# Attention phase: V storage recast as three rotating half-buffers, a larger ring of probability tiles, and a new schedule for the V projection and the wo slab load

A Trainium2 kernel in raw Bass for eight cores, reviewed for correctness before it was run.

## The reference

~~~python
import numpy as np
import jax
import jax.numpy as jnp
def _softmax(x, axis=-1):
    return jax.nn.softmax(x, axis=axis)
def _gelu(x):
    return jax.nn.gelu(x, approximate=True)
def _silu(x):
    return jax.nn.silu(x)
def _sigmoid(x):
    return jax.nn.sigmoid(x)
def _layernorm(x, axis=-1, eps=1e-5):
    m = jnp.mean(x, axis=axis, keepdims=True)
    v = jnp.var(x, axis=axis, keepdims=True)
    return (x - m) / jnp.sqrt(v + eps)
def _scatter_add(tgt, idx, src, axis=0):
    return tgt.at[idx].add(src)
def _segment_sum(src, seg, n):
    return jax.ops.segment_sum(src, seg, n)
kernel_name = 'mk_seq_postln_d1_jaxref_2048_d8f579'
def setup_inputs(seed: int = 0):
    np.random.seed(seed)
    _w = jnp.asarray
    def _L0_attn_setup():
        import jax, jax.numpy as jnp
        import numpy as np
        import math
        DIM = 2048
        NH = 16
        Q_RANK = 1536
        KV_RANK = 512
        D_NOPE = 128
        D_ROPE = 64
        D_V = 128
        EPS = 1e-06
        B, S = (2, 2048)
        THETA = 10000.0
        def _rms_norm(x, w):
            return x * jax.lax.rsqrt(jnp.mean(x * x, axis=-1, keepdims=True) + EPS) * w
        def _rope_cos_sin(seq_len, d):
            inv_freq = 1.0 / THETA ** (jnp.arange(0, d, 2, dtype=jnp.float32) / d)
            t = jnp.arange(seq_len, dtype=jnp.float32)
            freqs = jnp.outer(t, inv_freq)
            return (jnp.cos(freqs), jnp.sin(freqs))
        def _apply_rope(x, cos, sin):
            x1 = x[..., 0::2]
            x2 = x[..., 1::2]
            c = cos[None, :, None, :]
            s = sin[None, :, None, :]
            o1 = x1 * c - x2 * s
            o2 = x1 * s + x2 * c
            return jnp.stack([o1, o2], axis=-1).reshape(x.shape)
        if __name__ == '__main__':
            inp = setup_inputs()
            y = jax.jit(reference)(**inp)
            print(y.shape, y.dtype)
        key = jax.random.key(seed)
        ks = jax.random.split(key, 10)
        sd = 0.02
        return {'x': jax.random.normal(ks[0], (B, S, DIM), dtype=jnp.float32), 'wq_down': jax.random.normal(ks[1], (Q_RANK, DIM), dtype=jnp.float32) * sd, 'wq_up': jax.random.normal(ks[2], (NH * D_NOPE, Q_RANK), dtype=jnp.float32) * sd, 'wq_rope': jax.random.normal(ks[3], (NH * D_ROPE, Q_RANK), dtype=jnp.float32) * sd, 'q_norm_w': jnp.ones((Q_RANK,), dtype=jnp.float32), 'wkv_down': jax.random.normal(ks[4], (KV_RANK, DIM), dtype=jnp.float32) * sd, 'kv_norm_w': jnp.ones((KV_RANK,), dtype=jnp.float32), 'wkv_up': jax.random.normal(ks[5], (NH * (D_NOPE + D_V), KV_RANK), dtype=jnp.float32) * sd, 'wk_rope': jax.random.normal(ks[6], (D_ROPE, DIM), dtype=jnp.float32) * sd, 'wo': jax.random.normal(ks[7], (DIM, NH * D_V), dtype=jnp.float32) * sd}
    _L0_attn_in = _L0_attn_setup()
    def _L0_ffn_setup():
        import jax, jax.numpy as jnp
        import numpy as np
        HIDDEN = 2048
        INTER = 8192
        MOE_INTER = 1024
        N_ROUTED = 8
        NUM_LOCAL = 8
        TOP_K = 2
        B, S = (4, 2048)
        def _mlp(x, gw, uw, dw):
            g = x @ gw.T
            u = x @ uw.T
            return g * jax.nn.sigmoid(g) * u @ dw.T
        key = jax.random.key(seed)
        ks = jax.random.split(key, 8)
        std = 0.02
        return {'hidden_states': jax.random.normal(ks[0], (B, S, HIDDEN), jnp.float32), 'router_weight': jax.random.normal(ks[1], (N_ROUTED, HIDDEN), jnp.float32) * std, 'sh_gate': jax.random.normal(ks[2], (INTER, HIDDEN), jnp.float32) * std, 'sh_up': jax.random.normal(ks[3], (INTER, HIDDEN), jnp.float32) * std, 'sh_down': jax.random.normal(ks[4], (HIDDEN, INTER), jnp.float32) * std, 'r_gate': jax.random.normal(ks[5], (MOE_INTER, HIDDEN), jnp.float32) * std, 'r_up': jax.random.normal(ks[6], (MOE_INTER, HIDDEN), jnp.float32) * std, 'r_down': jax.random.normal(ks[7], (HIDDEN, MOE_INTER), jnp.float32) * std}
    _L0_ffn_in = _L0_ffn_setup()
    _d = {
        "L0_attn_x": _L0_attn_in["x"],
        "L0_attn_wq_down": _L0_attn_in["wq_down"],
        "L0_attn_wq_up": _L0_attn_in["wq_up"],
        "L0_attn_wq_rope": _L0_attn_in["wq_rope"],
        "L0_attn_q_norm_w": _L0_attn_in["q_norm_w"],
        "L0_attn_wkv_down": _L0_attn_in["wkv_down"],
        "L0_attn_kv_norm_w": _L0_attn_in["kv_norm_w"],
        "L0_attn_wkv_up": _L0_attn_in["wkv_up"],
        "L0_attn_wk_rope": _L0_attn_in["wk_rope"],
        "L0_attn_wo": _L0_attn_in["wo"],
        "L0_ffn_router_weight": _L0_ffn_in["router_weight"],
        "L0_ffn_sh_gate": _L0_ffn_in["sh_gate"],
        "L0_ffn_sh_up": _L0_ffn_in["sh_up"],
        "L0_ffn_sh_down": _L0_ffn_in["sh_down"],
        "L0_ffn_r_gate": _L0_ffn_in["r_gate"],
        "L0_ffn_r_up": _L0_ffn_in["r_up"],
        "L0_ffn_r_down": _L0_ffn_in["r_down"],
    }
    _x0 = _d["L0_attn_x"]
    _d["L0_attn_x"] = jax.random.normal(jax.random.fold_in(jax.random.key(seed), 1), (2, 4096, 2048), dtype=_x0.dtype)
    del _x0
    return _d
def reference(L0_attn_x, L0_attn_wq_down, L0_attn_wq_up, L0_attn_wq_rope, L0_attn_q_norm_w, L0_attn_wkv_down, L0_attn_kv_norm_w, L0_attn_wkv_up, L0_attn_wk_rope, L0_attn_wo, L0_ffn_router_weight, L0_ffn_sh_gate, L0_ffn_sh_up, L0_ffn_sh_down, L0_ffn_r_gate, L0_ffn_r_up, L0_ffn_r_down):
    def _L0_attn_ref(x, wq_down, wq_up, wq_rope, q_norm_w, wkv_down, kv_norm_w, wkv_up, wk_rope, wo):
        import jax, jax.numpy as jnp
        import numpy as np
        import math
        DIM = 2048
        NH = 16
        Q_RANK = 1536
        KV_RANK = 512
        D_NOPE = 128
        D_ROPE = 64
        D_V = 128
        EPS = 1e-06
        B, S = (2, 2048)
        THETA = 10000.0
        def _rms_norm(x, w):
            return x * jax.lax.rsqrt(jnp.mean(x * x, axis=-1, keepdims=True) + EPS) * w
        def _rope_cos_sin(seq_len, d):
            inv_freq = 1.0 / THETA ** (jnp.arange(0, d, 2, dtype=jnp.float32) / d)
            t = jnp.arange(seq_len, dtype=jnp.float32)
            freqs = jnp.outer(t, inv_freq)
            return (jnp.cos(freqs), jnp.sin(freqs))
        def _apply_rope(x, cos, sin):
            x1 = x[..., 0::2]
            x2 = x[..., 1::2]
            c = cos[None, :, None, :]
            s = sin[None, :, None, :]
            o1 = x1 * c - x2 * s
            o2 = x1 * s + x2 * c
            return jnp.stack([o1, o2], axis=-1).reshape(x.shape)
        if __name__ == '__main__':
            inp = setup_inputs()
            y = jax.jit(reference)(**inp)
            print(y.shape, y.dtype)
        bs, seq_len, _ = x.shape
        q_c = _rms_norm(x @ wq_down.T, q_norm_w)
        q_nope = (q_c @ wq_up.T).reshape(bs, seq_len, NH, D_NOPE)
        q_pe = (q_c @ wq_rope.T).reshape(bs, seq_len, NH, D_ROPE)
        kv_c = _rms_norm(x @ wkv_down.T, kv_norm_w)
        kv_up = (kv_c @ wkv_up.T).reshape(bs, seq_len, NH, D_NOPE + D_V)
        k_nope = kv_up[..., :D_NOPE]
        v = kv_up[..., D_NOPE:]
        k_rope_shared = (x @ wk_rope.T).reshape(bs, seq_len, 1, D_ROPE)
        cos, sin = _rope_cos_sin(seq_len, D_ROPE)
        q_pe = _apply_rope(q_pe, cos, sin)
        k_rope_shared = _apply_rope(k_rope_shared, cos, sin)
        k_rope = jnp.broadcast_to(k_rope_shared, (bs, seq_len, NH, D_ROPE))
        q = jnp.concatenate([q_nope, q_pe], axis=-1)
        k = jnp.concatenate([k_nope, k_rope], axis=-1)
        scale = 1.0 / math.sqrt(D_NOPE + D_ROPE)
        scores = jnp.einsum('bqhd,bkhd->bhqk', q, k) * scale
        causal = jnp.tril(jnp.ones((seq_len, seq_len), dtype=bool))
        scores = jnp.where(causal[None, None], scores, -jnp.inf)
        probs = jax.nn.softmax(scores.astype(jnp.float32), axis=-1).astype(q.dtype)
        out = jnp.einsum('bhqk,bkhd->bqhd', probs, v)
        out = out.reshape(bs, seq_len, NH * D_V)
        return out @ wo.T
    def _L0_ffn_ref(hidden_states, router_weight, sh_gate, sh_up, sh_down, r_gate, r_up, r_down):
        import jax, jax.numpy as jnp
        import numpy as np
        HIDDEN = 2048
        INTER = 8192
        MOE_INTER = 1024
        N_ROUTED = 8
        NUM_LOCAL = 8
        TOP_K = 2
        B, S = (4, 2048)
        def _mlp(x, gw, uw, dw):
            g = x @ gw.T
            u = x @ uw.T
            return g * jax.nn.sigmoid(g) * u @ dw.T
        Bsz, Seq, H = hidden_states.shape
        x = hidden_states.reshape(-1, H)
        logits = x.astype(jnp.float32) @ router_weight.astype(jnp.float32).T
        topk_vals, topk_idx = jax.lax.top_k(logits, TOP_K)
        topk_w = jax.nn.softmax(topk_vals, axis=-1)
        slot_mask = (topk_idx < NUM_LOCAL).astype(topk_w.dtype)
        comb_w = jnp.sum(topk_w * slot_mask, axis=-1).astype(x.dtype)
        shared = _mlp(x, sh_gate, sh_up, sh_down)
        routed = _mlp(x, r_gate, r_up, r_down) * comb_w[:, None]
        return (shared + routed).reshape(Bsz, Seq, H)
    x = L0_attn_x
    x = _layernorm(x + _L0_attn_ref(x, L0_attn_wq_down, L0_attn_wq_up, L0_attn_wq_rope, L0_attn_q_norm_w, L0_attn_wkv_down, L0_attn_kv_norm_w, L0_attn_wkv_up, L0_attn_wk_rope, L0_attn_wo), axis=-1)
    x = _layernorm(x + _L0_ffn_ref(x, L0_ffn_router_weight, L0_ffn_sh_gate, L0_ffn_sh_up, L0_ffn_sh_down, L0_ffn_r_gate, L0_ffn_r_up, L0_ffn_r_down), axis=-1)
    return x
~~~

## The kernel before

This version passed the check below.

Parts that the change does not touch are left out, as marked.

~~~python
import numpy as np
import ml_dtypes
from contextlib import ExitStack
import concourse.bass as bass
import concourse.mybir as mybir
from concourse.bass_utils import run_bass_kernel_spmd
F32 = mybir.dt.float32
BF16 = mybir.dt.bfloat16
AX = mybir.AxisListType.X
AF = mybir.ActivationFunctionType
ALU = mybir.AluOpType
NH, DN, DR, DV = 16, 128, 64, 128
QR, KVR, D = 1536, 512, 2048
S = 4096
TOK = 1024
EPS_RMS, EPS_LN = 1e-6, 1e-5
SCALE = float(1.0 / np.sqrt(DN + DR))
PI = float(np.pi)
LN1E4 = float(np.log(10000.0))
NDC = D // 128
NRC = QR // 128
NKC = KVR // 128
NGI = 72
NGR = NGI // 8
class Sem:
    __slots__ = ("h", "n")
    def __init__(self, nc, st, name):
        self.h = st.enter_context(nc.semaphore(name))
        self.n = 0
    def inc(self, inst, k=1):
        inst.then_inc(self.h, k)
        self.n += k
    def wait(self, eng):
        if self.n:
            eng.wait_ge(self.h, self.n)
class Tokens:
    def __init__(self, nc, st):
        self.nc, self.st = nc, st
        self.held = {}
    def counter(self, name):
        return Sem(self.nc, self.st, name)
    def done(self, sem_, inst, k=1):
        sem_.inc(inst, k)
        return (sem_, sem_.n)
    def need(self, eng, *tokens):
        for tok in tokens:
            if tok is None:
                continue
            key = (id(eng), id(tok[0]))
            if self.held.get(key, 0) < tok[1]:
                self.held[key] = tok[1]
                eng.wait_ge(tok[0].h, tok[1])
def emit_attn(nc, tk, at, PS, kvc, kr, qspn, qspp, wku, msk, OH):
    ten, vec, sca, gps, syn = nc.tensor, nc.vector, nc.scalar, nc.gpsimd, nc.sync
    need, done = tk.need, tk.done
    V2 = [at(f"V2_{i}", [128, 2 * S], BF16, 72 + 16 * i) for i in range(2)]
    NKB = 12
    KB = at("KB", [128, NKB * 512], BF16, 104)
    wkg = [at(f"wkgC{i}", [128, NKC * 512], BF16, 116 + 4 * i)
           for i in range(2)]
    PtB = at("PtB", [128, 32 * 512], BF16, 124)
    PtA = at("PtA", [128, 16 * 512], BF16, 156)
    NP = 10
    P = [at(f"P{i}", [128, 1024], BF16, 172 + 2 * i) for i in range(NP)]
    qn = [at(f"qnC{i}", [128, TOK], BF16, 192 + 2 * i) for i in range(2)]
    qp = [at(f"qpC{i}", [128, TOK], BF16, 196 + 2 * i) for i in range(2)]
    idb = at("idb", [128, 128], BF16, 200)
    mskb = at("mskb", [128, 512], BF16, 200.25)
    nbm = at("nbm", [128, 40], F32, 201.25)
    nm = at("nm", [128, 40], F32, 201.5)
    ssum = at("ssum", [128, 40], F32, 201.75)
    fs = at("fs", [128, 40], F32, 202)
    tot = at("tot", [128, 16], F32, 202.25)
    rt = at("rt", [128, 16], F32, 202.375)
    jnk = at("jnk", [128, 8], F32, 202.5)
    idi = at("idi", [128, 128], F32, 172)
    c_pe, c_act, c_dve, c_pool = (tk.counter(f"a_{e}")
                                  for e in ("pe", "act", "dve", "pool"))
    d_msk = tk.counter("d_msk")
    d_q = [tk.counter(f"d_q{i}") for i in range(2)]
    d_wk = [tk.counter(f"d_wk{i}") for i in range(2)]
    d_tp = [tk.counter(f"d_tp{t}") for t in range(9)]
    def pe(inst):
        return done(c_pe, inst)
    def act(inst):
        return done(c_act, inst)
    def dve(inst):
        return done(c_dve, inst)
    def pool(inst):
        return done(c_pool, inst)
    blocks = []
    for t in range(8, 0, -1):
        for off in range(0, t * 512, 1024):
            blocks.append((t, off, min(1024, t * 512 - off)))
    NB = len(blocks)
    cols_of = {t: [b for b in range(NB) if blocks[b][0] == t]
               for t in range(1, 9)}
    msk_in = done(d_msk, gps.dma_start(mskb[:], msk), 16)
    t = pool(gps.iota(idi[:], [[1, 128]], channel_multiplier=-1,
                      allow_small_or_imprecise_dtypes=True))
    need(vec, t)
    idb_in = dve(vec.tensor_scalar(idb[:], idi[:], 0.0, 1.0, ALU.is_equal,
                                   ALU.mult))
    need(gps, t)
    for i in range(2):
        pool(gps.memset(qp[i][64:128, :], 0.0))
    zero_in = pool(gps.memset(kr[64:128, :], 0.0))
    wku_r = wku.rearrange("(c p) o -> p c o", p=128)
    wk_in, wk_used = {}, {}
    q_in, s_end = {}, {}
    k_in, v_in = {}, {}
    s_free = [None] * 3
    f_free = [None] * 2
    p_free = [None] * NP
    p_held = [0] * NP
    to_turn = []
    pt_in = {}
    pv_used = {}
    o_in = {}
    n_blk = [0]
    def load_wk(g):
        need(gps, wk_used.get(g - 2))
        wk_in[g] = done(d_wk[g % 2], gps.dma_start(
            wkg[g % 2][:].rearrange("p (c o) -> p c o", c=NKC),
            wku_r[:, :, g * 512:(g + 1) * 512]), 16)
    def load_q(h):
        u = h % 2
        need(syn, s_end.get(h - 2))
        done(d_q[u], syn.dma_start(qn[u][:], qspn[h]), 16)
        q_in[h] = done(d_q[u], syn.dma_start(qp[u][0:64, :], qspp[h]), 16)
    def fbank(f):
        return PS[:, 3072 + f * 512:3584 + f * 512]
    def kslot(h, blk):
        n = (h * 8 + 7 - blk) % NKB
        return KB[:, n * 512:(n + 1) * 512]
    def evict(on_act, dst, src, tok):
        if on_act:
            need(sca, tok)
            return act(sca.activation(dst, src, AF.Copy))
        need(vec, tok)
        return dve(vec.tensor_copy(dst, src))
    def k_job(h, j, f, on_act):
        g, hh, blk = h // 2, h % 2, 7 - j
        need(ten, f_free[f], wk_in[g])
        for rc in range(NKC):
            mm = ten.matmul(
                fbank(f), wkg[g % 2][:, rc * 512 + hh * 128:
                                     rc * 512 + hh * 128 + 128],
                kvc[:, rc * S + blk * 512:rc * S + blk * 512 + 512],
                start=(rc == 0), stop=(rc == NKC - 1))
        wk_used[g] = pe(mm)
        f_free[f] = k_in[h] = evict(on_act, kslot(h, blk), fbank(f),
                                    wk_used[g])
    def v_job(g, i, f, on_act):
        need(ten, f_free[f], wk_in[g])
        for kc in (2 * i, 2 * i + 1):
            for rc in range(NKC):
                mm = ten.matmul(
                    fbank(f)[:, (kc % 2) * 256:(kc % 2) * 256 + 256],
                    kvc[:, rc * S + kc * 128:rc * S + kc * 128 + 128],
                    wkg[g % 2][:, rc * 512 + 256:rc * 512 + 512],
                    start=(rc == 0), stop=(rc == NKC - 1))
        wk_used[g] = pe(mm)
        f_free[f] = evict(on_act, V2[g % 2][:, i * 512:(i + 1) * 512],
                          fbank(f), wk_used[g])
        v_in.setdefault(g, {})[on_act] = f_free[f]
    def pv_chunk(h, t0, c):
        Pt = PtA if t0 == 1 else PtB
        lo = max(t0, c + 1) - t0
        if c == 0:
            need(ten, f_free[0], *v_in[h // 2].values(),
                 *(pt_in[(h, t)] for t in range(t0, t0 + 4)))
        for kc in range(4 * c, 4 * c + 4):
            mm = ten.matmul(
                fbank(0)[:, lo * 128:512],
                V2[(h // 2) % 2][:, kc * 256 + (h % 2) * 128:
                                 kc * 256 + (h % 2) * 128 + 128],
                Pt[:, kc * 512 + lo * 128:kc * 512 + 512],
                start=(kc == 0), stop=(kc == 4 * t0 + 11))
        pv_used[(h, t0, c)] = pe(mm)
        if c == t0 + 2:
            o = h * TOK + (t0 - 1) * 128
            f_free[0] = o_in[(h, t0)] = evict(
                False, OH[:, o:o + 512], fbank(0), pv_used[(h, t0, c)])
    def col(a, h, b, e=1):
        o = (h % 2) * NB + b
        return a[:, o:o + e]
    sum_in = {}
    fs_in = {}
    ring_of = {}
    def s_block(h, b):
        t, off, w = blocks[b]
        n = n_blk[0]
        n_blk[0] += 1
        w3, pr = n % 3, n % NP
        assert p_free[pr] is not p_held[pr]
        p_held[pr] = p_free[pr]
        ring_of[(h, b)] = pr
        B = PS[:, w3 * 1024:w3 * 1024 + w]
        q0 = (t - 1) * 128
        if b == 0:
            need(ten, q_in[h], k_in[h], idb_in, zero_in, msk_in)
        need(ten, s_free[w3])
        for so in range(0, w, 512):
            ko = off + so
            diag = ko == (t - 1) * 512
            ten.matmul(B[:, so:so + 512], qn[h % 2][:, q0:q0 + 128],
                       kslot(h, ko // 512), start=True, stop=False)
            mm = ten.matmul(B[:, so:so + 512], qp[h % 2][:, q0:q0 + 128],
                            kr[:, ko:ko + 512], start=False, stop=not diag)
            if diag:
                mm = ten.matmul(B[:, so:so + 512], idb[:], mskb[:],
                                start=False, stop=True)
        s_in = s_end[h] = pe(mm)
        need(vec, s_in)
        m_in = dve(vec.tensor_reduce(col(nbm, h, b), B, axis=AX, op=ALU.max,
                                     negate=True))
        need(vec, m_in)
        if off == 0:
            nm_in = dve(vec.tensor_scalar(col(nm, h, b), col(nbm, h, b),
                                          SCALE, 0.0, ALU.mult, ALU.add))
        else:
            nm_in = dve(vec.tensor_scalar(
                col(nm, h, b), col(nbm, h, b), SCALE, col(nm, h, b - 1),
                ALU.mult, ALU.min))
        need(sca, s_in, nm_in, p_free[pr])
        s_free[w3] = sum_in[(h, b)] = act(sca.activation(
            P[pr][:, 0:w], B, AF.Exp, bias=col(nm, h, b), scale=SCALE,
            accum_out=col(ssum, h, b)))
        bs = cols_of[t]
        if b == bs[-1] and len(bs) > 1:
            fs_in[(h, t)] = act(sca.activation(
                col(fs, h, bs[0], len(bs)), col(nm, h, bs[0], len(bs)),
                AF.Exp, bias=col(nm, h, b), scale=-1.0))
    def finish(h, t):
        bs = cols_of[t]
        o = (h % 2) * 8 + t - 1
        r = rt[:, o:o + 1]
        if len(bs) > 1:
            need(vec, sum_in[(h, bs[-1])], fs_in[(h, t)])
            tt = dve(vec.scalar_tensor_tensor(
                jnk[:, 0:len(bs)], col(fs, h, bs[0], len(bs)), 1.0,
                col(ssum, h, bs[0], len(bs)), ALU.mult, ALU.mult,
                accum_out=tot[:, o:o + 1]))
            need(vec, tt)
            r_in = dve(vec.reciprocal(r, tot[:, o:o + 1]))
        else:
            need(vec, sum_in[(h, bs[0])])
            r_in = dve(vec.reciprocal(r, col(ssum, h, bs[0])))
        for b in bs:
            w = blocks[b][2]
            pr = ring_of[(h, b)]
            need(gps, r_in)
            p_in = pool(gps.tensor_scalar(
                P[pr][:, 0:w], P[pr][:, 0:w], r,
                col(fs, h, b) if len(bs) > 1 else 1.0, ALU.mult, ALU.mult))
            to_turn.append((h, b, pr, p_in))
    def turn_blocks():
        while to_turn:
            h, b, pr, p_in = to_turn[0]
            t, off, w = blocks[b]
            t0 = 1 if t < 5 else 5
            freed = (h - 1, t0, (off + w) // 512 - 1)
            if h > 0 and freed not in pv_used:
                return
            to_turn.pop(0)
            Pt = (PtA if t < 5 else PtB)[:].rearrange("k (c q) -> k c q",
                                                      q=512)
            need(syn, p_in, pv_used.get(freed))
            pt_in[(h, t)] = done(d_tp[t], syn.dma_start(
                Pt[:, off // 128:(off + w) // 128,
                   (t - t0) * 128:(t - t0) * 128 + 128],
                P[pr][:, 0:w].rearrange("q (c k) -> q c k", k=128),
                transpose=True), 16)
            if b == cols_of[t][-1]:
                for i in cols_of[t]:
                    p_free[ring_of[(h, i)]] = pt_in[(h, t)]
    load_q(0)
    load_q(1)
    load_wk(0)
    load_wk(1)
    for j in range(8):
        k_job(0, j, j % 2, j % 2 == 0)
    for i in range(16):
        v_job(0, i, i % 2, i % 2 == 0)
    for h in range(NH):
        jobs = []
        last = h == NH - 1
        if h > 0:
            sp = 8 if last else 15
            jobs += [(sp * c / 8, pv_chunk, (h - 1, 5, c)) for c in range(8)]
            jobs += [(sp + 1.5 + 1.2 * c, pv_chunk, (h - 1, 1, c))
                     for c in range(4)]
        if not last:
            for j, p in enumerate((3, 7, 10.5, 14, 17, 20, 24.5, 28.5)):
                jobs.append((p, k_job, (h + 1, j, 1, True)))
        g = h // 2 + 1
        if g < NH // 2:
            for i in range(8):
                jobs.append((22 + 1.75 * i, v_job,
                             (g, 8 * (h % 2) + i, 0 if i % 2 else 1,
                              i % 4 == 3)))
        jobs.sort(key=lambda x: x[0])
        unit = 0
        late = []
        for b in range(NB):
            while jobs and jobs[0][0] <= unit:
                _, fn, a = jobs.pop(0)
                fn(*a)
            s_block(h, b)
            t, off, w = blocks[b]
            unit += w // 512
            if late and late[0][0] <= b:
                finish(h, late.pop(0)[1])
            turn_blocks()
            if b == cols_of[t][-1]:
                late.append((b + 2, t))
            if b == 3 and h >= 1 and h + 1 < NH:
                load_q(h + 1)
            if b == 8 and h % 2 == 1 and h // 2 + 2 < NH // 2:
                load_wk(h // 2 + 2)
        for _, fn, a in jobs:
            fn(*a)
        for _, t in late:
            finish(h, t)
        turn_blocks()
        if h == NH - 2:
            yield {"kv_used": wk_used[NH // 2 - 1], "s14": s_end[h],
                   "pv13": pv_used[(h - 1, 1, 3)]}
    for c in range(8):
        pv_chunk(NH - 1, 5, c)
    res = {"pvb": {c: pv_used[(NH - 1, 5, c)] for c in range(8)},
           "ob": o_in[(NH - 1, 5)], "s15": s_end[NH - 1],
           "s_free": s_free, "f_free": f_free}
    yield res
    for c in range(4):
        pv_chunk(NH - 1, 1, c)
    res["pva"] = pv_used[(NH - 1, 1, 3)]
    res["oa"] = o_in[(NH - 1, 1)]
    yield res
def emit_tail(nc, tk, at, PS, xr, wo_, rw, wgu, wdn, out_, OH, attn):
    ten, vec, sca, gps, syn = nc.tensor, nc.vector, nc.scalar, nc.gpsimd, nc.sync
    need, done = tk.need, tk.done
    NT = TOK // 128
    xs = [at(f"xs{i}", [128, D], F32, o) for i, o in
          enumerate((104, 144, 152, 160, 112, 120, 128, 136))]
    x1T = at("x1T", [128, NDC * TOK], BF16, 168)
    W0 = at("W0", [128, 16384], BF16, 0)
    W1 = at("W1", [128, 16384], BF16, 72)
    stg = [at(f"stg{i}", [128, D], BF16, 32 + 4 * i) for i in range(2)]
    rwt = [stg[i][:].bitcast(F32) for i in range(2)]
    gs = [at(f"gs{i}", [128, 512], BF16, 200 + i) for i in range(2)]
    small = at("small", [128, 448], F32, 202.75)
    names = (("stats", 24), ("mv", 2), ("sdv", 1), ("rst", 1), ("nmr", 1),
             ("lg", 8), ("lgh", 8), ("tmk", 8), ("m1", 1), ("m2", 1),
             ("cmb", 1))
    part, o = {}, 0
    for name, k in names:
        part[name] = small[:, o:o + k * NT]
        o += k * NT
    stats, mv, sdv, rst, nmr, lg, lgh, tmk, m1, m2, cmb = (
        part[name] for name, _ in names)
    pg = [PS[:, 2048 + k * 512:2560 + k * 512] for k in range(2)]
    pu = [PS[:, 3072 + k * 512:3584 + k * 512] for k in range(2)]
    pd = [PS[:, k * 512:(k + 1) * 512] for k in range(4)]
    c_pe, c_act, c_dve = (tk.counter(f"c_{e}") for e in ("pe", "act", "dve"))
    d_xs = [tk.counter(f"d_xs{i}") for i in range(NT)]
    d_o = tk.counter("d_o")
    d_wo = [tk.counter(f"d_wo{i}") for i in range(4)]
    d_tr = [tk.counter(f"d_tr{i}") for i in range(2)]
    d_gu = [tk.counter(f"d_gu{i}") for i in range(4)]
    d_wd = [tk.counter(f"d_wd{i}") for i in range(4)]
    d_rw = [tk.counter(f"d_rw{i}") for i in range(2)]
    d_out = tk.counter("d_out")
    def pe(inst):
        return done(c_pe, inst)
    def act(inst):
        return done(c_act, inst)
    def dve(inst):
        return done(c_dve, inst)
    def xtile(i, a=0, b=D):
        return xs[i][:, a:b]
    pd_free = [None] * 4
    n_pd = [0]
    def next_pd():
        k = n_pd[0] % 4
        n_pd[0] += 1
        need(ten, pd_free[k])
        return k
    def row_stats(i, db, after):
        need(vec, after)
        return dve(vec.bn_stats(
            stats[:, i * 24 + db * 6:i * 24 + db * 6 + 6],
            xtile(i, db * 512, db * 512 + 512)))
    def row_norm(i, after):
        need(vec, after)
        t = dve(vec.bn_aggr(mv[:, 2 * i:2 * i + 2],
                            stats[:, i * 24:i * 24 + 24]))
        need(vec, t)
        t = dve(vec.tensor_scalar(sdv[:, i:i + 1], mv[:, 2 * i + 1:2 * i + 2],
                                  1.0, EPS_LN, ALU.mult, ALU.add))
        need(sca, t)
        t = act(sca.activation(sdv[:, i:i + 1], sdv[:, i:i + 1], AF.Sqrt))
        need(vec, t)
        t = dve(vec.reciprocal(rst[:, i:i + 1], sdv[:, i:i + 1]))
        need(vec, t)
        return dve(vec.tensor_scalar(nmr[:, i:i + 1], mv[:, 2 * i:2 * i + 1],
                                     rst[:, i:i + 1], -1.0, ALU.mult, ALU.mult))
    wo_used = [None] * 4
    tr_done = [None] * 2
    x1T_in = [None] * NT
    x1_in = [None] * NT
    x1T3 = x1T[:].rearrange("p (c t) -> p c t", c=NDC)
    def x1_tile(i, after):
        t = row_norm(i, after)
        s = i % 2
        need(vec, tr_done[s])
        t2 = dve(vec.tensor_scalar(stg[s][:], xtile(i), mv[:, 2 * i:2 * i + 1],
                                   rst[:, i:i + 1], ALU.subtract, ALU.mult))
        need(syn, t2)
        tr_done[s] = done(d_tr[s], syn.dma_start(
            x1T3[:, :, i * 128:(i + 1) * 128], stg[s][:], transpose=True), 16)
        x1T_in[i] = tr_done[s]
        need(sca, t, t2)
        x1_in[i] = act(sca.activation(xtile(i), xtile(i), AF.Identity,
                                      bias=nmr[:, i:i + 1],
                                      scale=rst[:, i:i + 1]))
    def wo_slab(db):
        return (W0 if db < 2 else W1)[:, db % 2 * 8192:db % 2 * 8192 + 8192]
    wo_in, xs_in = {}, {}
    def load_wo(db, *after):
        need(gps, *after)
        wo_in[db] = done(d_wo[db], gps.dma_start(wo_slab(db), wo_[db]), 16)
    def load_x(eng, i, *after):
        need(eng, *after)
        xs_in[i] = done(d_xs[i], eng.dma_start(
            xtile(i), xr[i * 128:(i + 1) * 128, :]), 16)
    def project(i, db):
        need(ten, wo_in[db])
        k = next_pd()
        for h in range(NH):
            mm = ten.matmul(
                pd[k], OH[:, h * TOK + i * 128:h * TOK + i * 128 + 128],
                wo_slab(db)[:, h * 512:h * 512 + 512],
                start=(h == 0), stop=(h == NH - 1))
        wo_used[db] = t = pe(mm)
        need(vec, t, xs_in[i])
        xd = xtile(i, db * 512, db * 512 + 512)
        pd_free[k] = dve(vec.tensor_tensor(xd, xd, pd[k], ALU.add))
        t = row_stats(i, db, pd_free[k])
        if db == 3:
            x1_tile(i, t)
    a = next(attn)
    load_wo(0, a["kv_used"])
    load_wo(1)
    load_wo(2, a["pv13"])
    load_x(syn, 4, a["s14"])
    a = next(attn)
    load_x(sca, 5, a["pvb"][0])
    load_x(sca, 6, a["pvb"][2])
    load_x(sca, 7, a["pvb"][4])
    load_x(syn, 0, a["s15"])
    load_x(syn, 1, a["pvb"][6])
    pd_free[0] = pd_free[1] = a["s_free"][0]
    pd_free[2] = pd_free[3] = a["s_free"][1]
    need(ten, a["ob"])
    for i in (4, 5):
        for db in (0, 1):
            project(i, db)
    a = next(attn)
    load_wo(3, a["pva"])
    load_x(syn, 2, a["pva"])
    load_x(syn, 3)
    pg_free = [a["s_free"][2]] * 2
    pu_free = list(a["f_free"])
    for i in (6, 7):
        for db in (0, 1):
            project(i, db)
    need(ten, a["oa"])
    for i in range(4):
        for db in (0, 1):
            project(i, db)
    for db in (2, 3):
        for i in (4, 5, 6, 7, 0, 1, 2, 3):
            project(i, db)
    gu_in = {}
    gu_used = {}
    wd_in = {}
    wd_used = {}
    def gu(gi):
        s = gi % 4
        return W0[:, s * 4096:(s + 1) * 4096]
    def wd(u):
        s = u % 4
        return W1[:, s * 4096:(s + 1) * 4096]
    def load_gu(gi):
        need(gps, wo_used[1] if gi < 4 else gu_used[gi - 4])
        gu_in[gi] = done(d_gu[gi % 4], gps.dma_start(gu(gi), wgu[gi]), 16)
    def load_wd(u):
        need(gps, wo_used[2] if u < 2 else wo_used[3] if u < 4
             else wd_used[u - 4])
        wd_in[u] = done(d_wd[u % 4], gps.dma_start(wd(u), wdn[u]), 16)
    for gi in range(4):
        load_gu(gi)
    for u in range(4):
        load_wd(u)
    n_step = [0]
    gs_free = [None] * 2
    h_in = {}
    h_used = [None] * 2
    def gate_up(gi, tt):
        w = n_step[0] % 2
        n_step[0] += 1
        need(ten, gu_in[gi], *x1T_in[tt * 4:tt * 4 + 4])
        wt = gu(gi)
        toks = []
        for half, (bank_, free) in enumerate(((pg[w], pg_free),
                                              (pu[w], pu_free))):
            need(ten, free[w])
            for dc in range(NDC):
                mm = ten.matmul(
                    bank_, wt[:, half * 2048 + dc * 128:
                                 half * 2048 + dc * 128 + 128],
                    x1T[:, dc * TOK + tt * 512:dc * TOK + tt * 512 + 512],
                    start=(dc == 0), stop=(dc == NDC - 1))
            toks.append(pe(mm))
        gu_used[gi] = toks[1]
        need(sca, toks[0], gs_free[w])
        pg_free[w] = act(sca.activation(gs[w][:], pg[w], AF.Silu))
        b, ic = (gi // 8) % 2, gi % 8
        if ic == 0:
            need(vec, h_used[b])
        need(vec, toks[1], pg_free[w])
        o = b * 8192 + ic * TOK + tt * 512
        pu_free[w] = dve(vec.tensor_tensor(OH[:, o:o + 512], gs[w][:],
                                           pu[w], ALU.mult))
        gs_free[w] = pu_free[w]
        h_in[(gi // 8, tt)] = pu_free[w]
    def down_block(g, i, db):
        b = g % 2
        k = next_pd()
        need(ten, wd_in[g * 4 + db], h_in[(g, i // 4)])
        wt = wd(g * 4 + db)
        for ic in range(8):
            o = b * 8192 + ic * TOK + i * 128
            mm = ten.matmul(pd[k], OH[:, o:o + 128],
                            wt[:, ic * 512:ic * 512 + 512],
                            start=(ic == 0), stop=(ic == 7))
        t = pe(mm)
        wd_used[g * 4 + db] = t
        h_used[b] = t
        need(vec, t, x1_in[i])
        xd = xtile(i, db * 512, db * 512 + 512)
        if g < NGR - 1:
            pd_free[k] = dve(vec.tensor_tensor(xd, xd, pd[k], ALU.add))
        else:
            pd_free[k] = dve(vec.scalar_tensor_tensor(
                xd, pd[k], cmb[:, i:i + 1], xd, ALU.mult, ALU.add))
        return pd_free[k]
    def down(g):
        for db in range(4):
            for i in range(NT):
                down_block(g, i, db)
            load_wd((g + 1) * 4 + db)
    rw_used = [None] * 2
    rw_in = [None] * 2
    N_LG = 128
    def load_rw(r):
        if r >= 16:
            return
        e, half = r // 2, r % 2
        need(syn, rw_used[half], tr_done[half])
        src = rw[e:e + 1, half * 1024:half * 1024 + 1024]
        rw_in[half] = done(d_rw[half], syn.dma_start(
            rwt[half], src.partition_broadcast(128)), 16)
    def logits_part(n):
        r, i = n // 8, n % 8
        e, half = r // 2, r % 2
        q = i * 8 + e
        need(vec, rw_in[half], x1_in[i])
        dst = (lgh if half == 0 else lg)[:, q:q + 1]
        jk = PS[:, (n % 2) * 1024:(n % 2) * 1024 + 1024]
        need(vec, pd_free[2 * (n % 2)], pd_free[2 * (n % 2) + 1])
        t = dve(vec.scalar_tensor_tensor(
            jk, xtile(i, half * 1024, half * 1024 + 1024), 1.0, rwt[half],
            ALU.mult, ALU.mult, accum_out=dst))
        pd_free[2 * (n % 2)] = pd_free[2 * (n % 2) + 1] = t
        rw_used[half] = t
        if i == 7:
            load_rw(r + 2)
    def comb():
        l3 = lg.rearrange("p (i e) -> p i e", e=8)
        t3 = tmk.rearrange("p (i e) -> p i e", e=8)
        need(vec, *rw_used)
        t = dve(vec.tensor_tensor(lg, lg, lgh, ALU.add))
        need(vec, t)
        t = dve(vec.reduce_max(m1, l3, axis=AX))
        need(vec, t)
        t = dve(vec.tensor_tensor(t3, l3, m1.unsqueeze(2).to_broadcast(
            [128, NT, 8]), ALU.subtract))
        need(vec, t)
        t = dve(vec.tensor_scalar(lgh, tmk, 0.0, -1e30, ALU.is_ge,
                                  ALU.mult))
        need(vec, t)
        t = dve(vec.tensor_tensor(tmk, tmk, lgh, ALU.add))
        need(vec, t)
        t = dve(vec.reduce_max(m2, t3, axis=AX))
        need(sca, t)
        t = act(sca.activation(m2, m2, AF.Exp))
        need(vec, t)
        t = dve(vec.tensor_scalar(m1, m2, 1.0, 0.0, ALU.add, ALU.add))
        need(vec, t)
        t = dve(vec.reciprocal(m1, m1))
        need(vec, t)
        t = dve(vec.tensor_tensor(m2, m2, m1, ALU.mult))
        need(vec, t)
        cmb_in = dve(vec.tensor_tensor(cmb, m1, m2, ALU.add))
        need(vec, cmb_in)
    steps = [(0, 1), (1, 1), (0, 0), (1, 0)]
    steps += [(gi, tt) for gi in range(2, NGI) for tt in (1, 0)]
    n_lg = 0
    for gi, tt in steps:
        gate_up(gi, tt)
        if tt == 0 and gi + 4 < NGI:
            load_gu(gi + 4)
        if (gi, tt) == (1, 0):
            load_rw(0)
            load_rw(1)
        for _ in range(4 + tt if gi >= 2 else 0):
            if n_lg < N_LG:
                logits_part(n_lg)
                n_lg += 1
        if (gi, tt) == (15, 0):
            while n_lg < N_LG:
                logits_part(n_lg)
                n_lg += 1
            comb()
            down(0)
        if tt == 1 and gi >= 16 and gi % 8 == 0:
            down(gi // 8 - 1)
    g = NGR - 1
    for i in range(NT):
        for db in range(4):
            t = row_stats(i, db, down_block(g, i, db))
        t = row_norm(i, t)
        need(sca, t)
        t = act(sca.activation(xtile(i), xtile(i), AF.Identity,
                               bias=nmr[:, i:i + 1], scale=rst[:, i:i + 1]))
        need(syn, t)
        out_in = done(d_out, syn.dma_start(out_[i * 128:(i + 1) * 128, :],
                                           xtile(i)), 16)
    need(syn, out_in)
def build_nc():
    nc = bass.Bass("TRN2", target_bir_lowering=False)
    ten, vec, sca, gps, syn = nc.tensor, nc.vector, nc.scalar, nc.gpsimd, nc.sync
    def din(name, shape):
        return nc.dram_tensor(name, shape, F32, kind="ExternalInput").ap()
# ... lines 658 to 660 left out
    wqu = din("wqu", [QR, D])
    wqr = din("wqr", [QR, NH * DR])
    qnw = din("qnw", [128, NRC])
    wkd = din("wkd", [D, KVR])
    knw = din("knw", [128, NKC])
    wku = din("wku", [KVR, NH * 256])
    wkr = din("wkr", [D, DR])
    xr = din("xr", [TOK, D])
    wo_ = din("wo", [4, 128, NH * 512])
    rw = din("rw", [8, D])
    wgu = din("wgu", [NGI, 128, 2 * NDC * 128])
# ... lines 672 to 674 left out
    out_ = nc.dram_tensor("out", [TOK, D], F32, kind="ExternalOutput").ap()
    qspn = nc.dram_tensor("qspn", [NH, 128, TOK], BF16, kind="Internal").ap()
    qspp = nc.dram_tensor("qspp", [NH, DR, TOK], BF16, kind="Internal").ap()
    st = ExitStack()
    with st:
        def sem(name):
            return Sem(nc, st, name)
        def sb(name, shape, dt):
            return st.enter_context(nc.sbuf_tensor(name, shape, dt))
        def ps(name, shape):
            return st.enter_context(nc.psum_tensor(name, shape, F32))
# ... lines 686 to 714 left out
        def psem(kind="c"):
            p = _pool[kind]
            if _pool_i[kind] >= len(p):
                p.append(Sem(nc, st, f"pool_{kind}{len(p)}"))
            s_ = p[_pool_i[kind]]
            _pool_i[kind] += 1
# ... lines 721 to 745 left out
        _C = LN1E4 / 32.0
        _CHI = float(np.float32(_C))
        _CLO = _C - _CHI
# ... lines 749 to 760 left out
        ptb = stT.enter_context(nc.psum_tensor("ptb", [128, 512], F32))
        stQ = ExitStack()
        cosq = stQ.enter_context(nc.sbuf_tensor("cosq", [128, TOK], F32))
        sinq = stQ.enter_context(nc.sbuf_tensor("sinq", [128, TOK], F32))
        ifq128 = stQ.enter_context(nc.sbuf_tensor("ifq128", [128, 1], F32))
        posq_sb = stQ.enter_context(nc.sbuf_tensor("posq_sb", [1, TOK], F32))
        def mk_tb_scratch(stx, tag, rows=32):
            return (stx.enter_context(
                        nc.sbuf_tensor(f"tbred{tag}", [rows, 512], F32)),
                    stx.enter_context(
                        nc.sbuf_tensor(f"tbo{tag}", [rows, 512], F32)),
                    stx.enter_context(
                        nc.sbuf_tensor(f"tbk{tag}", [rows, 512],
                                       mybir.dt.int32)),
                    stx.enter_context(
                        nc.sbuf_tensor(f"tbf{tag}", [rows, 512], F32)))
# ... lines 777 to 833 left out
        with ExitStack() as stA:
            def sbA(name, shape, dt):
                return stA.enter_context(nc.sbuf_tensor(name, shape, dt))
# ... lines 837 to 853 left out
            psA = lambda n, s: stA.enter_context(nc.psum_tensor(n, s, F32))
# ... lines 855 to 958 left out
            s_sqA[1].wait(ten)
            for h in range(NH):
                sl = h % 3
                for tt in range(2):
# ... lines 963 to 970 left out
                    if tt == 1:
                        s_wuf[sl].inc(i)
                    else:
                        s_mmA.inc(i)
                    eng_sem = s_wuf[sl] if tt == 1 else s_mmA
                    eng_sem.wait(sca)
                    s_stgn[u].wait(sca)
# ... lines 978 to 981 left out
                    s_stgn[u].inc(i, 16)
                if h + 3 < NH:
                    load_wu(h + 3)
            s_spq = pswd()
            for g4 in range(4):
                sl = g4 % 2
                for half, dst in ((0, qpe_e), (1, qpe_o)):
# ... lines 989 to 1000 left out
                    if half == 1:
                        s_wrf[sl].inc(i)
                    else:
                        s_mmA.inc(i)
                    eng_sem = s_wrf[sl] if half == 1 else s_mmA
                    eng_sem.wait(sca)
                    s_rope.wait(sca)
# ... lines 1008 to 1055 left out
        with ExitStack() as stB:
            def sbB(name, shape, dt):
                return stB.enter_context(nc.sbuf_tensor(name, shape, dt))
# ... lines 1059 to 1074 left out
            psB = lambda n, s: stB.enter_context(nc.psum_tensor(n, s, F32))
# ... lines 1076 to 1232 left out
        PS = st.enter_context(nc.psum_tensor("PS", [128, 4096], F32))
        OH = at("OH", [128, NH * TOK], BF16, 40)
# ... lines 1235 to 1250 left out
def _wku_perm():
    idx = []
    for g in range(NH // 2):
        h0, h1 = 2 * g, 2 * g + 1
        idx += [np.arange(h0 * 256, h0 * 256 + 128),
# ... lines 1256 to 1264 left out
def kernel(**inp):
    f32 = lambda k: np.asarray(inp["L0_" + k], dtype=np.float32)
    x = np.ascontiguousarray(f32("attn_x"))
    T = lambda a: np.ascontiguousarray(a.T)
# ... lines 1269 to 1272 left out
    wdn = wdn.reshape(4, 512, NGR, 8, 128).transpose(2, 0, 4, 3, 1)
    wo = f32("attn_wo").reshape(4, 512, NH, 128).transpose(0, 3, 2, 1)
    shared = {
        "wqd": T(f32("attn_wq_down")),
# ... lines 1277 to 1313 left out
~~~

## The change

The change stores V in half-sequence buffers that rotate over three 8 KB slots instead of two full 16 KB ones. The 8 KB saved becomes four more slots in the P ring, so softmax can run further ahead of the transposes. The V projection of the first head pair moves out of the prologue and is spread through head 0. Later halves are produced one per head, just before they are needed. The tail loads wo slab 2 once the last reader of the memory it overlays has finished.

~~~diff
--- before.py
+++ after.py
@@ -52,17 +52,18 @@
                 eng.wait_ge(tok[0].h, tok[1])
 def emit_attn(nc, tk, at, PS, kvc, kr, qspn, qspp, wku, msk, OH):
     ten, vec, sca, gps, syn = nc.tensor, nc.vector, nc.scalar, nc.gpsimd, nc.sync
     need, done = tk.need, tk.done
-    V2 = [at(f"V2_{i}", [128, 2 * S], BF16, 72 + 16 * i) for i in range(2)]
+    VH = [at(f"VH{i}", [128, S], BF16, 72 + 8 * i) for i in range(3)]
     NKB = 12
     KB = at("KB", [128, NKB * 512], BF16, 104)
     wkg = [at(f"wkgC{i}", [128, NKC * 512], BF16, 116 + 4 * i)
            for i in range(2)]
     PtB = at("PtB", [128, 32 * 512], BF16, 124)
     PtA = at("PtA", [128, 16 * 512], BF16, 156)
-    NP = 10
-    P = [at(f"P{i}", [128, 1024], BF16, 172 + 2 * i) for i in range(NP)]
+    P = [at(f"P{i}", [128, 1024], BF16, o) for i, o in
+         enumerate((*range(96, 104, 2), *range(172, 192, 2)))]
+    NP = len(P)
     qn = [at(f"qnC{i}", [128, TOK], BF16, 192 + 2 * i) for i in range(2)]
     qp = [at(f"qpC{i}", [128, TOK], BF16, 196 + 2 * i) for i in range(2)]
     idb = at("idb", [128, 128], BF16, 200)
     mskb = at("mskb", [128, 512], BF16, 200.25)
@@ -150,8 +151,10 @@
                 start=(rc == 0), stop=(rc == NKC - 1))
         wk_used[g] = pe(mm)
         f_free[f] = k_in[h] = evict(on_act, kslot(h, blk), fbank(f),
                                     wk_used[g])
+    def vslot(g, kc):
+        return VH[(2 * g + kc // 16) % 3][:, kc % 16 * 256:kc % 16 * 256 + 256]
     def v_job(g, i, f, on_act):
         need(ten, f_free[f], wk_in[g])
         for kc in (2 * i, 2 * i + 1):
             for rc in range(NKC):
@@ -160,9 +163,10 @@
                     kvc[:, rc * S + kc * 128:rc * S + kc * 128 + 128],
                     wkg[g % 2][:, rc * 512 + 256:rc * 512 + 512],
                     start=(rc == 0), stop=(rc == NKC - 1))
         wk_used[g] = pe(mm)
-        f_free[f] = evict(on_act, V2[g % 2][:, i * 512:(i + 1) * 512],
+        o = i % 8 * 512
+        f_free[f] = evict(on_act, VH[(2 * g + i // 8) % 3][:, o:o + 512],
                           fbank(f), wk_used[g])
         v_in.setdefault(g, {})[on_act] = f_free[f]
     def pv_chunk(h, t0, c):
         Pt = PtA if t0 == 1 else PtB
@@ -172,10 +176,9 @@
                  *(pt_in[(h, t)] for t in range(t0, t0 + 4)))
         for kc in range(4 * c, 4 * c + 4):
             mm = ten.matmul(
                 fbank(0)[:, lo * 128:512],
-                V2[(h // 2) % 2][:, kc * 256 + (h % 2) * 128:
-                                 kc * 256 + (h % 2) * 128 + 128],
+                vslot(h // 2, kc)[:, (h % 2) * 128:(h % 2) * 128 + 128],
                 Pt[:, kc * 512 + lo * 128:kc * 512 + 512],
                 start=(kc == 0), stop=(kc == 4 * t0 + 11))
         pv_used[(h, t0, c)] = pe(mm)
         if c == t0 + 2:
@@ -280,10 +283,8 @@
     load_wk(0)
     load_wk(1)
     for j in range(8):
         k_job(0, j, j % 2, j % 2 == 0)
-    for i in range(16):
-        v_job(0, i, i % 2, i % 2 == 0)
     for h in range(NH):
         jobs = []
         last = h == NH - 1
         if h > 0:
@@ -293,13 +294,16 @@
                      for c in range(4)]
         if not last:
             for j, p in enumerate((3, 7, 10.5, 14, 17, 20, 24.5, 28.5)):
                 jobs.append((p, k_job, (h + 1, j, 1, True)))
-        g = h // 2 + 1
-        if g < NH // 2:
+        if h == 0:
+            jobs += [(1 + 2.1 * i, v_job, (0, i, 0, i % 4 == 3))
+                     for i in range(16)]
+        elif not last:
+            g = (h + 1) // 2
             for i in range(8):
                 jobs.append((22 + 1.75 * i, v_job,
-                             (g, 8 * (h % 2) + i, 0 if i % 2 else 1,
+                             (g, 8 * (1 - h % 2) + i, 0 if i % 2 else 1,
                               i % 4 == 3)))
         jobs.sort(key=lambda x: x[0])
         unit = 0
         late = []
@@ -324,10 +328,9 @@
         for _, t in late:
             finish(h, t)
         turn_blocks()
         if h == NH - 2:
-            yield {"kv_used": wk_used[NH // 2 - 1], "s14": s_end[h],
-                   "pv13": pv_used[(h - 1, 1, 3)]}
+            yield {"kv_used": wk_used[NH // 2 - 1], "s14": s_end[h]}
     for c in range(8):
         pv_chunk(NH - 1, 5, c)
     res = {"pvb": {c: pv_used[(NH - 1, 5, c)] for c in range(8)},
            "ob": o_in[(NH - 1, 5)], "s15": s_end[NH - 1],
@@ -452,16 +455,16 @@
             x1_tile(i, t)
     a = next(attn)
     load_wo(0, a["kv_used"])
     load_wo(1)
-    load_wo(2, a["pv13"])
     load_x(syn, 4, a["s14"])
     a = next(attn)
     load_x(sca, 5, a["pvb"][0])
     load_x(sca, 6, a["pvb"][2])
     load_x(sca, 7, a["pvb"][4])
     load_x(syn, 0, a["s15"])
     load_x(syn, 1, a["pvb"][6])
+    load_wo(2, a["pvb"][7])
     pd_free[0] = pd_free[1] = a["s_free"][0]
     pd_free[2] = pd_free[3] = a["s_free"][1]
     need(ten, a["ob"])
     for i in (4, 5):
~~~

## The check

The check is the build for the chip, then a run in the instruction-level simulator with its race detector on. The run must end, and the outputs must be finite and agree with the reference within bounds. The ways it can end:

A. it passes
B. a data race: two accesses to the same memory (SBUF, PSUM or DRAM) that nothing orders, a PSUM bank conflict among them
C. a semaphore race: a wait that different increments can meet, or an increment or clear that is not ordered with a wait and can change what the wait sees
D. deadlock or hang: instructions wait on each other for ever, whether the build finds the cycle, the simulator stops, or the run times out
E. NaN or inf turns up in an output or on the way
F. wrong values: finite, but they differ from the reference by more than the check allows
G. a read of memory that was never written or still holds another tile's data, or an access out of bounds
H. the build refuses the kernel: no space, an operand or instruction that the hardware rules do not allow, or a check of the builder such as low-precision accumulation
I. the chip stops the program with an error

## The review, before the run

**V rotation.** Half `2g + kc//16` lives in slot `% 3`.
- Half 0 of pair g is written in iteration 2g-1. It replaces half 2g-3, whose last PV ran in iteration 2g-2.
- Half 1 is written in iteration 2g at units 22 and later. It replaces half 2g-2, whose last PV job sits at 16.5+3.6 = 20.1 in the same iteration.
- Jobs are sorted, and the eviction waits on a PE token issued after those PV matmuls. The PSUM page of the Trainium skill says matmuls complete in program order, so the reuse is ordered.
- Write offset `i % 8 * 512` equals read offset `kc % 16 * 256` for kc = 2i. Safe.

**PV waits on V.** `v_in[g]` keeps the last token per evicting engine. Both halves are emitted before the first PV of pair g. Safe.

**PSUM bank 6 (`fbank(0)`).** PV accumulates there across chunks. Head 0 has no PV, and later v_jobs start at 22. No job cuts into an open group. Safe.

**wkg reuse.** `load_wk(m+2)` in iteration 2m+1 follows every k_job and v_job of pair m, all emitted by iteration 2m. Safe.

**P ring.** Slots 0..3 lie at 96..104, clear of VH (72..96) and KB (from 104). `idi` now overlays P4, first written at block 4, after PE waited on `idb_in`. With 14 slots the reuse distance only grows, so the assertion still holds. `fs`, `nm`, `ssum` and `rt` repeat after 40 blocks. Safe.

**Tail overlays.**
- Slab 2 covers 72..88. Its last reader is half 15 in slot 0, read by `pv_chunk(15, 5, 4..7)`, and `pvb[7]` covers it.
- Slab 3 covers VH2 and P0..P3. `pva` follows the last VH2 read, and PE had waited for all the head-15 transposes.
- `kv_used` now ends with the pair-7 v_jobs of head 14. Safe.

**Deadlock.** Every wait names a token emitted earlier, so no cycle can form.

**Prologue into head 0: the least trusted place.** The prologue is now only `k_job(0, j, j % 2, j % 2 == 0)` for eight j. Even j use bank 6 and are evicted by ScalarE. Odd j use bank 7 and are evicted by VectorE.

`f_free[f] = k_in[h] = evict(...)` keeps one token, so `k_in[0]` is the VectorE token of j=7. The last waits PE performs up to this point are:
- j=6 waits on `f_free[0]`, the ScalarE eviction of j=4.
- j=7 waits on `f_free[1]`, the VectorE eviction of j=5.
- `s_block(0, 0)` waits on `q_in[0]` (DMA), `k_in[0]` (VectorE), `idb_in` (VectorE), `zero_in` (Pool) and `msk_in` (DMA). `s_free[0]` is None.

None of these waits covers the ScalarE eviction of j=6. VectorE's j=7 eviction waits only on PE, so there is no indirect path either.

Block 0 is `(8, 0, 1024)`. Its second half, `ko = 512`, reads `kslot(0, 1)`, which is KB slot 6. That slot is exactly what j=6 (blk 1) writes through ScalarE.

In the old version the prologue's `v_job(0, 0, 0, ...)` ran `need(ten, f_free[0])`. That token was the j=6 ScalarE eviction, so PE picked up the missing edge by accident. The new first v_job has key 1. At b = 0 `unit` is 0, so `s_block(0, 0)` is emitted first. The v_job comes only before b = 1, too late for this read.

The engines are unsynchronised without a semaphore (architecture page of the Trainium skill), so ScalarE's write of KB slot 6 and PE's read of it are unordered. In practice ScalarE probably finishes while PE runs j=7, so the values would likely be right. A race detector that follows semaphores still reports the pair. Later heads evict K only on ScalarE, so one token suffices there.

Chances: A 4%, B 90%, C 1%, D 1%, E 1%, F 1%, G 1%, H 1%, I 0%.

Forecast: B.

## The result

The version failed with a data race.

~~~text
RaceCondition: Single-core race (core 0)
READ(KB_3679) without proper synchronization with prior op WRITE(KB_3679) which is Activation instruction #205, but this READ is only synchronized with Activation instructions through #204.
Prior Instruction I-3773 : ACT Activation out=[dt.bfloat16@KB_3679_set+3072:[[6144, 128], [1, 512]]] in=[dt.float32@PS_set+3072:[[4096, 128], [1, 512]], 0, 1, 0] func=ActivationFunctionType.Copy  update:S[a_act]++1
Current Instruction I-3787 :  PE Matmult out=[dt.float32@PS_set+512:[[4096, 128], [1, 512]]] in=[dt.bfloat16@KB_3679_set+3072:[[6144, 128], [1, 512]], dt.bfloat16@qnC0_3698_set+896:[[1024, 128], [1, 128]]] start_tensor_calc=True stop_tensor_calc=False tile_size=(128, 128) tile_position=(0, 0) 
~~~

## The repair

A later version passed the same check. Against the failing version:

~~~diff
--- before.py
+++ after.py
@@ -144,20 +144,20 @@
         g, hh, blk = h // 2, h % 2, 7 - j
         need(ten, f_free[f], wk_in[g])
         for rc in range(NKC):
             mm = ten.matmul(
                 fbank(f), wkg[g % 2][:, rc * 512 + hh * 128:
                                      rc * 512 + hh * 128 + 128],
                 kvc[:, rc * S + blk * 512:rc * S + blk * 512 + 512],
                 start=(rc == 0), stop=(rc == NKC - 1))
         wk_used[g] = pe(mm)
-        f_free[f] = k_in[h] = evict(on_act, kslot(h, blk), fbank(f),
-                                    wk_used[g])
+        f_free[f] = evict(on_act, kslot(h, blk), fbank(f), wk_used[g])
+        k_in.setdefault(h, {})[on_act] = f_free[f]
     def vslot(g, kc):
         return VH[(2 * g + kc // 16) % 3][:, kc % 16 * 256:kc % 16 * 256 + 256]
     def v_job(g, i, f, on_act):
         need(ten, f_free[f], wk_in[g])
         for kc in (2 * i, 2 * i + 1):
             for rc in range(NKC):
                 mm = ten.matmul(
                     fbank(f)[:, (kc % 2) * 256:(kc % 2) * 256 + 256],
                     kvc[:, rc * S + kc * 128:rc * S + kc * 128 + 128],
@@ -196,19 +196,19 @@
         n = n_blk[0]
         n_blk[0] += 1
         w3, pr = n % 3, n % NP
         assert p_free[pr] is not p_held[pr]
         p_held[pr] = p_free[pr]
         ring_of[(h, b)] = pr
         B = PS[:, w3 * 1024:w3 * 1024 + w]
         q0 = (t - 1) * 128
         if b == 0:
-            need(ten, q_in[h], k_in[h], idb_in, zero_in, msk_in)
+            need(ten, q_in[h], *k_in[h].values(), idb_in, zero_in, msk_in)
         need(ten, s_free[w3])
         for so in range(0, w, 512):
             ko = off + so
             diag = ko == (t - 1) * 512
             ten.matmul(B[:, so:so + 512], qn[h % 2][:, q0:q0 + 128],
                        kslot(h, ko // 512), start=True, stop=False)
             mm = ten.matmul(B[:, so:so + 512], qp[h % 2][:, q0:q0 + 128],
                             kr[:, ko:ko + 512], start=False, stop=not diag)
             if diag:
~~~

## Why

**The fault.** `k_in[h]` holds one token, but the prologue fills head 0's K slots from two engines. The line is `f_free[f] = k_in[h] = evict(on_act, kslot(h, blk), fbank(f),`. The caller is `k_job(0, j, j % 2, j % 2 == 0)`, so even j evict on ScalarE and odd j on VectorE. Each call overwrites the last, so after j=7 `k_in[0]` names only VectorE's final copy. ScalarE's j=6 copy survives in `f_free[0]` alone.

**Matching the message.**
- For j=6, blk is 1, and `kslot(0, 1)` gives n = (7 - 1) % 12 = 6. The offset is 6 * 512 = 3072, the `KB_3679_set+3072` of the write, done by an `ACT Activation` with `func=ActivationFunctionType.Copy`.
- The reader is a PE matmul with `PS_set+512` and `qnC0_3698_set+896`. Block 0 is (8, 0, 1024), so q0 = 7 * 128 = 896 and w3 = 0. At `so` = 512, `ko` is 512, which again selects `kslot(0, 1)`.
- It is the matmul with `start=True, stop=False`, as printed.

**Why nothing ordered them.**
1. PE issues j=6 after waiting on the j=4 ScalarE eviction. That is its newest ScalarE wait, which agrees with "only synchronized with Activation instructions through #204" against a write numbered #205.
2. PE issues j=7 after waiting on the VectorE eviction of j=5.
3. At b = 0, `need(ten, q_in[h], k_in[h], idb_in, zero_in, msk_in)` waits on DMA, VectorE and Pool tokens. `s_free[0]` is None.
4. The first matmul, at `so` = 0, reads slot 7, which j=7 wrote through VectorE; it is ordered. The second reads slot 6 and is not.

**Why the old version passed.** After the K jobs it ran sixteen prologue V jobs. The first, `v_job(0, 0, 0, ...)`, executed `need(ten, f_free[f], wk_in[g])` with `f_free[0]` equal to the j=6 token. That bank-reuse wait also ordered the KB read. The change deleted that loop and gave the first V job key 1, while `unit` is 0 at b = 0. The V job is therefore emitted after block 0. It does restore the wait before block 1, and block 0 reads only slots 7 and 6, so by this count the printed matmul is the one exposed read.

**The repair.** `k_in.setdefault(h, {})[on_act] = f_free[f]` keeps the latest token of each evicting engine. `need(ten, q_in[h], *k_in[h].values(), idb_in, zero_in, msk_in)` waits on all of them. Each engine's counter rises in issue order, so its last token covers its earlier copies. For head 0 PE now waits on both j=6 (ScalarE) and j=7 (VectorE).

This is a real cure, since it adds the missing semaphore wait. Both lines are needed, the first to keep the token and the second to use it. The separate `f_free[f] = evict(...)` line only splits the old double assignment; bank reuse is unchanged. For heads 1 to 15 every K job passes `True`, so the dictionary has one entry and the waits are as before.

The V rotation, the longer P ring and the moved `load_wo(2, ...)` do not appear in the repair, and the later version passed with them as they stand. The run stopped at the race, so it does not show whether the failing version's values would have been right.

## On a chip

It could do harm, because only a semaphore wait would order ScalarE's write and TensorE's read and none does, and an early read would take stale or half-written K for one block of head 0. By the cycle costs on the VectorE page of the Trainium skill, the ScalarE copy takes about (172 + 512) / 1.2 ≈ 570 ns, while PE must first run j=7's four matmuls and wait for VectorE's copy of about 660 ns, so the values would usually be right. That estimate rests on the skill page and the code; no chip run is shown.

## The review in hindsight

The forecast and the cause were both right. The deciding step was to list the last waits PE performs before `s_block(0, 0)` and set the engine of each token beside the engine that wrote each KB slot. That left the ScalarE eviction of j=6 uncovered. The offset worked out there, KB slot 6 at `ko = 512`, is the +3072 in the message.

The second useful step was to ask what the deleted prologue V loop had ordered besides V, which turned up `need(ten, f_free[0])` as an accidental edge. Noting that the first v_job has key 1 while `unit` is 0 closed the question of whether the new schedule brought that edge back in time.

The areas marked safe are consistent with the later pass, whose repair leaves them alone. The remark that ScalarE probably finishes during j=7 came without numbers, but it did not affect the forecast.

## What to carry to other kernels

When a change deletes or moves a block of work, list the waits that the block performed and ask which later reads relied on them, including reads of buffers the block never touched. Where one variable records "data ready" and several engines write the data, keep at least one token per engine and wait on all of them; the last token written does not cover another engine's writes unless its own instruction was ordered after them. The latest token of an engine stands for its earlier writes where that engine completes in order, as ScalarE and VectorE do; DMAs do not complete in order. Check the prologue separately from the steady state, since here only head 0 alternated its K evictions between two engines.
